# A change to a kernel

A Trainium2 kernel in raw Bass. Each change is traced through the code before it is run; then its result is given, and at the end why.

## The inputs

The reference program's inputs, by name, type and shape:

~~~text
L0_attn_x: float32 [2, 1024, 512]
L0_attn_wq: float32 [512, 4096]
L0_attn_wk: float32 [512, 1024]
L0_attn_wv: float32 [512, 1024]
L0_attn_wo: float32 [4096, 512]
L0_ffn_w12: float32 [1024, 512]
L0_ffn_b12: float32 [1024]
L0_ffn_w3: float32 [512, 512]
L0_ffn_b3: float32 [512]
L0_c: float32 [2, 512]
L0_wmod: float32 [512, 3072]
~~~

## The kernel

This version passes the check below. Parts that the changes do not touch are left out, as marked.

~~~python
from contextlib import ExitStack
import concourse.bass as bass
from concourse import mybir
P = 128
F32 = mybir.dt.float32
F32R = mybir.dt.float32r
U8 = mybir.dt.uint8
ALU = mybir.AluOpType
ACT = mybir.ActivationFunctionType
AX = mybir.AxisListType
EPS = 1e-5
MIN_GATE = 0.25
# ... lines 13 to 35 left out
def adaln_block(nc, x, wq, wk, wv, wo, w12, b12, w3, b3, cond, wmod, cos, sin, x1_spill, out):
    B, SEQ, D = x.shape
    DH = cos.shape[0]
    NKV = wk.shape[1] // DH
    G = wq.shape[1] // DH // NKV
    M = w3.shape[0]
    KT = D // P
    NT = SEQ // P
    CH = 4
    CT = CH * P
    SCALE = float(DH) ** -0.5
    assert (B, NT, KT, G, DH, M, D) == (2, 8, 4, 4, 128, 512, 512)
    STEPS = B * NKV
    with ExitStack() as ctx:
        def sb(name, shape, dt):
            return ctx.enter_context(nc.sbuf_tensor(name, shape, dt))
        def sem(name):
            return ctx.enter_context(nc.semaphore(name))
        base = {}
        def sbr(name, shape, dt):
            base[name] = nc.sbuf_base
            return sb(name, shape, dt)
        def over(name, region, offset, shape, dt):
# ... lines 59 to 65 stand in the diff
        tab = sbr("tab", [P, 2, SEQ], F32)
        bc = sbr("bc", [P, 3, B, D], F32)
        st = sb("st", [P, 5, 512], F32)
        rA = sb("rA", [P, 3, 512], F32)
# ... lines 70 to 72 left out
        pm = sbr("pm", [P, 2, 2, G, P], F32R)
        oT = sbr("oT", [P, 2, G, P], F32R)
        xin = sb("xin", [P, 2, D], F32)
        xh = sbr("xh", [P, 2, D], F32)
        ident = sb("ident", [P, P], F32)
        swapped = sb("swapped", [P, 2, 64], U8)
        modT = sb("modT", [P, 4, KT, B], F32)
# ... lines 80 to 82 left out
        half = sb("half", [P, 1], F32)
        stat = sb("stat", [P, 2, 6], F32)
        hstat = sb("hstat", [P, 6], F32)
        hmv = sb("hmv", [P, 4], F32)
        mv = sb("mv", [P, 2, 4], F32)
        mx = sb("mx", [P, 2, G], F32)
        nb = sb("nb", [P, 2, G], F32)
# ... lines 90 to 116 stand in the diff
             "u_plo", "u_mask", "u_av", "u_ohi", "u_olo", "u_op", "u_y"))
        j_pe, j_act, j_done = sem("j_pe"), sem("j_act"), sem("j_done")
        v_turn, v_half = sem("v_turn"), sem("v_half")
        r_cos, r_sin, r_sum, r_hi = sem("r_cos"), sem("r_sin"), sem("r_sum"), sem("r_hi")
        w_in = [sem(f"w_in{i}") for i in range(5)]
        w_hi, w_lo = sem("w_hi"), sem("w_lo")
        x_in = [sem(f"x_in{i}") for i in range(2)]
        l_stat, l_var, l_rstd, l_norm, l_hi = (sem(n) for n in ("l_stat", "l_var", "l_rstd", "l_norm", "l_hi"))
# ... lines 125 to 140 stand in the diff
            return bass.AP(pS, first, [[1024, P], [512 + step, 2], [256, 2], [1, width]])
        def blocks(q, part):
            return q[:, part].rearrange("p h q -> p (h q)").rearrange("p (t h q) -> p t h q", t=2 * CH, h=G)
        block = ctx.enter_context(nc.Block())
# ... lines 145 to 170 stand in the diff
            if t < 8:
                return x1b[:, t - 4, :]
            return y[:, t - 8, :]
        def ln_dst(L, part):
            if L < NT:
                return hT[:, part, :, L * P:(L + 1) * P]
            return qT[(L // 4) % 2][:, part, :, (L % 4) * P:(L % 4 + 1) * P]
# ... lines 178 to 183 left out
        def _(pe):
# ... lines 185 to 228 left out
            def bank_free(f, per, j, r=None):
                f.wait(j_act, per, j - 1)
                if r is None:
                    f.wait(j_done, per, j - 1)
                elif r:
                    f.wait(r_cos, PER_R, r)
# ... lines 235 to 244 left out
            def turn_v(f, j):
                f.wait(j_act, PER_J, j + 1)
                f.wait(j_done, PER_J, j - 5)
                for t in range(CH):
                    last = nc.tensor.transpose(pXx[:, t * P:(t + 1) * P], rB[:, j % 3, t * P:(t + 1) * P], ident[:])
# ... lines 250 to 262 stand in the diff
                bank_free(Frame(pe, 0), 0, j)
                pe.wait_ge(w_in[W % 5], 16 * (W // 5 + 1))
                for k in range(KT):
                    last = nc.tensor.transpose(pP[j % 2][:, k * P:(k + 1) * P], st[:, W % 5, k * P:(k + 1) * P],
# ... lines 267 to 281 left out
            def slot_late(f, u, b):
                js, second = u // NT, u % NT >= CH
                if u == 5:
# ... lines 285 to 290 stand in the diff
                scores(f, u, b)
                if prev2:
                    p_times_v(f, u - 2, b if u >= 2 else b - 1)
                if prev:
                    trans(f, u - 1)
                jobs()
                if prev2:
                    out_proj(f, u - 2)
                late()
            def weight_pair(u, i):
                if u < NT - 1:
# ... lines 302 to 375 stand in the diff
                        unit_step(f, u, b, lambda: slot_jobs(f, u, b), lambda: slot_late(f, u, b))
                f = Frame(pe, s0 + NKV - 1)
# ... lines 378 to 452 left out
        def _(act):
            def split_weight(f, dst, W, slot):
                f.wait(w_in[slot], 32, 16 * (W // 5 + 1))
                nc.scalar.copy(dst, st[:, slot, :]).then_inc(w_hi, 1)
# ... lines 457 to 472 left out
            def swap(f, j):
                f.wait(j_pe, PER_J, j + 1)
                f.wait(j_done, PER_J, j - 2)
                r = j % 3
                nc.scalar.copy(rB[0:64, r, :], pP[j % 2][64:128, :])
                nc.scalar.copy(rB[64:128, r, :], pP[j % 2][0:64, :]).then_inc(j_act, 1)
            def rope_hi(f, name, ch, j, r):
                f.wait(r_sum, PER_R, r)
                if name == "K":
                    dst, src = kv[:, 0, 0, ch * CT:(ch + 1) * CT], rA[:, j % 3, :]
                else:
                    dst = blocks(qT[ch], 0)[:, :, SLOT[name] - 1, :]
                    src = rA[:, j % 3, :].rearrange("p (t q) -> p t q", q=64)
                nc.scalar.copy(dst, src).then_inc(r_hi, 1)
# ... lines 487 to 490 left out
            def v_hi(f, ch, v):
                f.wait(v_turn, PER_V, v)
                nc.scalar.copy(kv[:, 0, 1, ch * CT:(ch + 1) * CT], pXx[:]).then_inc(v_half, 1)
            def jobs_act(f, u, b, js=0):
# ... lines 495 to 507 left out
                elif t % CH == 2:
                    hi("Q1"), sw("Q2"), sw("Q3")
                else:
# ... lines 511 to 529 stand in the diff
                dst = hT[:, 0, :, i * P:(i + 1) * P] if i < 8 else wp[:, 0, 0:4, (i - 8) * P:(i - 7) * P]
                last = nc.scalar.copy(dst, pP[j % 2][:].rearrange("p (k t) -> p k t", k=KT))
                last.then_inc(j_act, 1)
            def side_act(f, b):
                kind, of = (0, 1) if b == 0 else (2, 0)
# ... lines 535 to 547 left out
            def unit_step(f, u, b, jobs, prev=True, prev2=True, split=True):
# ... lines 549 to 557 left out
                if split and u in (3, 4, 5):
# ... lines 559 to 614 stand in the diff
                    f = Frame(act, s, regs, s0)
# ... lines 616 to 635 left out
            def ff_act(i):
# ... lines 637 to 641 left out
                nc.scalar.activation(pr[:, i % 2].rearrange("p h q -> p (h q)"), bank, ACT.Silu,
                                     bias=b12T[:, mp:mp + 1]).then_inc(f_silu, 1)
# ... lines 644 to 646 left out
                if c == 0 and mp == 0:
# ... lines 648 to 653 stand in the diff
                ff_act(i)
        @block.vector
        def _(dve):
# ... lines 657 to 684 left out
            def rope_cos(f, ch, j):
                f.wait(j_act, PER_J, j + 1)
                f.wait(j_done, PER_J, j - 2)
                nc.vector.tensor_tensor(rA[:, j % 3, :], pP[j % 2][:], tab[:, 0, ch * CT:(ch + 1) * CT],
                                        ALU.mult).then_inc(r_cos, 1)
            def rope_sum(f, j, r):
                f.wait(r_sin, PER_R, r)
                f.wait(r_cos, PER_R, r)
                nc.vector.tensor_tensor(rA[:, j % 3, :], rA[:, j % 3, :], rB[:, j % 3, :], ALU.add
                                        ).then_inc(r_sum, 1)
# ... lines 695 to 703 left out
            def v_lo(f, ch, v):
                f.wait(v_half, PER_V, v)
                nc.vector.tensor_tensor(kv[:, 1, 1, ch * CT:(ch + 1) * CT], pXx[:],
                                        kv[:, 0, 1, ch * CT:(ch + 1) * CT], ALU.subtract).then_inc(j_done, 1)
# ... lines 708 to 732 left out
            def late_dve(f, u, js=0):
                if u % CH == 3:
# ... lines 735 to 745 stand in the diff
                nc.vector.tensor_scalar(mv[:, L % 2, 2:3], mv[:, L % 2, 1:2], EPS, None, ALU.add
# ... lines 747 to 768 stand in the diff
                dst, hi = ((hT[:, a, :, i * P:(i + 1) * P] if i < 8 else wp[:, a, 0:4, (i - 8) * P:(i - 7) * P])
                           for a in (1, 0))
                nc.vector.tensor_tensor(dst, pP[j % 2][:].rearrange("p (k t) -> p k t", k=KT), hi, ALU.subtract
                                        ).then_inc(j_done, 1)
# ... lines 773 to 789 left out
            def split_weight(f, dst, W, slot):
                f.wait(w_hi, PER_W, W + 1)
                nc.vector.tensor_tensor(dst[1], st[:, slot, :], dst[0], ALU.subtract).then_inc(w_lo, 1)
# ... lines 793 to 821 left out
            nc.vector.tensor_tensor(csil[:].rearrange("p k b -> p b k"),
                                    pXx[:, 0:B * KT].rearrange("p (b k) -> p b k", b=B), cT[:, 1], ALU.mult
                                    ).then_inc(s_cdve, 1)
            for a in range(2):
                nc.vector.tensor_copy(swapped[0:64, a, :], rA[0:64, 2, P * a:P * a + 64])
# ... lines 827 to 849 stand in the diff
                                               op1=ALU.mult).then_inc(s_gdve, 1)
# ... lines 851 to 889 stand in the diff
                        unit_step(f, u, b, lambda mid: jobs_dve(f, u, b, mid, js=u // NT),
# ... lines 891 to 908 left out
            p_lo(fl, -1)
# ... lines 910 to 915 stand in the diff
                if i >= 3:
                    dve.wait_ge(f_hi, i - 2)
                    dve.wait_ge(f_lo, i - 2)
                bank = pS[:, 512:1024] if i % 2 == 0 else pAv[:]
# ... lines 920 to 928 left out
            def ff_gate(i):
                dve.wait_ge(f_out, i + 1)
# ... lines 931 to 937 stand in the diff
                if 3 <= i < 11:
# ... lines 939 to 949 left out
        def _(pool):
# ... lines 951 to 976 left out
            def ln_rstd(L):
                pool.wait_ge(l_var, L + 1)
                nc.gpsimd.tensor_tensor(mv[:, L % 2, 3:4], mv[:, L % 2, 2:3], half[:], ALU.pow).then_inc(l_rstd, 1)
# ... lines 980 to 982 left out
            def unit_step(f, u, b, jobs, prev=True):
                if prev:
                    mask(f, u - 1)
                normalise(f, u)
                jobs()
                if u == 4:
                    side_rstd(f)
# ... lines 990 to 996 stand in the diff
                nc.gpsimd.tensor_tensor(y[:, t, :], y[:, t, :], xin[:, xpos[("fin", NT * b + t)] % 2, :],
                                        ALU.add).then_inc(s_fin, 1)
            def spill(t):
                pool.wait_ge(s_fin, t + 1)
                pool.dma_start(x1_spill[t * P:(t + 1) * P, :], y[:, t, :]).then_inc(s_spill[t], 16)
            def clear_y(t):
                pool.wait_ge(s_spill[t], 16)
                pool.memset(y[:, t, :], 0.0).then_inc(s_zero, 1)
            def residual_bias(i):
                if i < NT:
# ... lines 1007 to 1017 stand in the diff
            nc.gpsimd.affine_select(out=rA[:, 2, 0:P], in_=rA[:, 2, 0:P], compare_op=ALU.is_ge, fill=0.0, base=0,
                                    pattern=[[-1, P]], channel_multiplier=1).then_inc(s_const, 1)
            nc.gpsimd.affine_select(out=rA[:, 2, P:2 * P], in_=rA[:, 2, P:2 * P], compare_op=ALU.is_gt, fill=0.0,
                                    base=0, pattern=[[1, P]], channel_multiplier=-1).then_inc(s_const, 1)
            pool.wait_ge(s_const, 5)
# ... lines 1023 to 1044 stand in the diff
                        clear_y(u + 4)
                if b == 1:
# ... lines 1047 to 1067 left out
            finish(fl, -1, 1)
            def ff_residual(i):
# ... lines 1070 to 1075 stand in the diff
                residual_bias(i)
                if i >= 4:
# ... lines 1078 to 1081 left out
        def _(sp):
            def load_piece(f, W, src):
                slot = W % 5
                f.wait(w_lo, PER_W, W - 4)
                f.stand()
                sp.dma_start(st[:, slot, :] if src.shape[-1] == 512 and len(src.shape) == 2 else
                             st[:, slot, :].rearrange("p (k n) -> p k n", k=KT), src).then_inc(w_in[slot], 16)
            def column_piece(w, col):
                return w.rearrange("(k p) n -> p k n", p=P)[:, :, bass.ds(col, DH)]
# ... lines 1091 to 1097 left out
                load_piece(f, W + 5, column_piece(wv, g * DH))
            def load_x(i):
# ... lines 1100 to 1132 stand in the diff
                if b == 1:
                    f.wait(s_zero, 1, 0)
                    f.stand()
                src = x[1, bass.ds(t * P, P), :] if b == 0 else x1_spill[bass.ds(t * P, P), :]
                sp.dma_start(hx[:], src).then_inc(h_in, 16)
# ... lines 1138 to 1146 left out
            for b in range(B):
# ... lines 1148 to 1153 left out
                    store_side(f, b, s - s0)
                f = Frame(sp, s0 + NKV - 1)
# ... lines 1156 to 1177 stand in the diff
                    sp.wait_ge(j_pe, FFN_JOB + i - 5 + 1)
                else:
                    sp.wait_ge(w_lo, W - 4)
# ... lines 1181 to 1186 left out
                    load_x(xpos[("fin", tile)])
                if i == 8:
                    sp.wait_ge(j_done, JB + PER_J * (STEPS - 1) + 5)
                    for t in range(4):
                        sp.wait_ge(s_spill[t], 16)
                    sp.dma_start(x1a[:], x1_spill[0:CT, :].rearrange("(t p) d -> p t d", p=P)
                                 ).then_inc(x1_in[0], 16)
# ... lines 1194 to 1201 stand in the diff
                sp.wait_ge(s_spill[t], 16)
            sp.wait_ge(u_av, PER_U * STEPS)
            sp.dma_start(x1b[:], x1_spill[CT:2 * CT, :].rearrange("(t p) d -> p t d", p=P)).then_inc(x1_in[1], 16)
# ... lines 1205 to 1221 left out
        args.append(nc.dram_tensor(name, a.shape, _mybir.dt.from_np(a.dtype), kind="ExternalInput").ap())
# ... lines 1223 to 1225 left out
    half = dh // 2
# ... lines 1227 to 1235 left out
~~~

## The check

Each version is built for the chip and then run in the instruction-level simulator with its race detector on. The run must end, and the outputs must be finite and agree with the reference within bounds. A version can fail by a data race, a semaphore race, a deadlock, NaN or inf, wrong values, a read of memory that it has not written, or a refusal by the build. The simulator fills memory that was never written with NaN and refuses most reads of bytes that still belong to an earlier tile.

## Change 1, to the kernel above

~~~diff
--- before.py
+++ after.py
@@ -59,7 +59,7 @@
             return nc.alloc_sbuf_tensor_at(name, shape, dt, offset=base[region] + offset)
         hT = sb("hT", [P, 2, KT, SEQ], F32R)
         wp = sb("wp", [P, 2, 6, 512], F32R)
-        wos = sb("wos", [P, 2, G, D], F32R)
+        wos = sbr("wos", [P, 2, G, D], F32R)
         qT = [sbr(f"qT{i}", [P, 2, G, CT], F32R) for i in range(2)]
         kv = sb("kv", [P, 2, 2, SEQ], F32R)
         y = sbr("y", [P, NT, D], F32)
@@ -90,27 +90,28 @@
         sums = sb("sums", [P, 2, G], F32)
         rs = sb("rs", [P, 2, G], F32)
         wm = [over(f"wm{i}", r, o, [P, KT, 512], F32) for i, (r, o) in enumerate(
-            [("qT0", 0), ("qT0", 8192), ("y", 0), ("qT1", 0), ("qT1", 8192), ("y", 8192)])]
-        grow = over("grow", "oT", 0, [B, 2, D], F32)
+            [("qT0", 0), ("qT0", 8192), ("wos", 0), ("qT1", 0), ("qT1", 8192), ("wos", 8192)])]
+        grow = over("grow", "xh", 0, [B, 2, D], F32)
         crow = over("crow", "pT", 0, [B, 2, D], F32)
         gmag = over("gmag", "pm", 0, [B, D], F32)
-        sel = over("sel", "xh", 0, [B, B, P], F32)
         c8 = over("c8", "pm", 7168, [B * KT, P], F32)
         hx = over("hx", "bc", 4096, [P, D], F32)
         hm = over("hm", "bc", 6144, [P, D], F32)
         hs = over("hs", "bc", 8192, [P, 2, KT, P], F32R)
         h_dram = [nc.dram_tensor(f"h_dram{i}", (P, 2, KT, SEQ), F32, kind="Internal").ap() for i in range(B)]
-        g_dram = nc.dram_tensor("g_dram", (1, 2 * B * D), F32, kind="Internal").ap()
+        g_dram = nc.dram_tensor("g_dram", (2, B, D), F32, kind="Internal").ap()
         x1a = over("x1a", "tab", 0, [P, CH, D], F32)
         x1b = over("x1b", "pm", 0, [P, CH, D], F32)
         pS = ctx.enter_context(nc.psum_tensor("pS", [P, 1024], F32))
         pTr, pAv, pOp, pXx, pP0, pP1 = (ctx.enter_context(nc.psum_tensor(n, [P, 512], F32))
                                         for n in ("pTr", "pAv", "pOp", "pXx", "pP0", "pP1"))
         pP = [pP0, pP1]
-        s_const, s_tab, s_b3, s_c = sem("s_const"), sem("s_tab"), sem("s_b3"), sem("s_c")
+        s_const, s_b12, s_c = sem("s_const"), sem("s_b12"), sem("s_c")
+        s_tab = [sem(f"s_tab{i}") for i in range(2)]
         s_wm = [sem(f"s_wm{i}") for i in range(6)]
-        s_cT, s_cact, s_cdve, s_row, s_rowc, s_mod, s_modT, s_gdve, s_gate, s_bc = (sem(n) for n in (
-            "s_cT", "s_cact", "s_cdve", "s_row", "s_rowc", "s_mod", "s_modT", "s_gdve", "s_gate", "s_bc"))
+        s_wmk = [[sem(f"s_wmk{i}{k}") for k in range(KT)] for i in range(2)]
+        s_cT, s_cact, s_cdve, s_row, s_rowc, s_mod, s_modT, s_gdve, s_bias = (sem(n) for n in (
+            "s_cT", "s_cact", "s_cdve", "s_row", "s_rowc", "s_mod", "s_modT", "s_gdve", "s_bias"))
         (u_scores, u_fill, u_merge, u_max, u_nbias, u_exp, u_rsum, u_norm, u_trans, u_phi, u_plo, u_mask, u_av,
          u_ohi, u_olo, u_op, u_y) = (sem(n) for n in (
              "u_scores", "u_fill", "u_merge", "u_max", "u_nbias", "u_exp", "u_rsum", "u_norm", "u_trans", "u_phi",
@@ -125,16 +126,20 @@
         h_in, h_stat, h_var, h_rstd, h_norm, h_tr, h_act, h_hi, h_lo, h_store = (sem(n) for n in (
             "h_in", "h_stat", "h_var", "h_rstd", "h_norm", "h_tr", "h_act", "h_hi", "h_lo", "h_store"))
         h_ld = [sem(f"h_ld{i}") for i in range(2)]
-        g_in = sem("g_in")
+        g_out, ga_in, g_in = sem("g_out"), sem("ga_in"), sem("g_in")
+        x0_in = [sem(f"x0_in{i}") for i in range(NT)]
+        l_tr, l_act, l_dve, l_chunk0, l_chunk1 = (sem(n) for n in ("l_tr", "l_act", "l_dve", "l_chunk0", "l_chunk1"))
         s_gated, s_fin, s_zero = sem("s_gated"), sem("s_fin"), sem("s_zero")
         s_spill = [sem(f"s_spill{i}") for i in range(NT)]
         x1_in = [sem(f"x1_in{i}") for i in range(2)]
         f_pe, f_silu, f_x4, f_hi, f_lo, f_out, f_gated, f_res, f_resb = (sem(n) for n in (
             "f_pe", "f_silu", "f_x4", "f_hi", "f_lo", "f_out", "f_gated", "f_res", "f_resb"))
         s_store = [sem(f"s_store{i}") for i in range(5)]
-        ROW_BLOCK = [0, 1, 2, 5, 3, 4]
-        row_banks = [bank[0:B, :] for bank in (pTr, pAv, pOp, pAv, pTr, pOp)]
-        gate_banks = [pAv[:], pOp[:], pXx[:], pAv[:]]
+        ROW_BLOCK = [0, 1, 3, 4, 2, 5]
+        row_banks = [bank[0:B, :] for bank in (pTr, pAv, pTr, pAv, pOp, pXx)]
+        ln_banks = [pP0[:], pP1[:], pS[:, 0:512], pS[:, 512:1024], pTr[:], pAv[:], pOp[:], pXx[:]]
+        def l_acted(L):
+            return L + 1 if L < 3 else L
         def window(a, hp):
             return 512 * a + 256 * hp
         def halves(first, step, width):
@@ -145,26 +150,18 @@
         SLOT = {"K": 0, "Q0": 1, "Q1": 2, "Q2": 3, "Q3": 4, "V": 5}
         JOBS_OF_U = [("K", "Q0"), ("Q1",), ("Q2", "Q3"), ("V",)]
         PER_J, PER_U, PER_W, PER_R, PER_V = 12, NT, 10, 10, 2
-        JB = 14
+        JB = 6
         def batch_of(s0):
             return s0 // NKV
         LN0, LN_TILES = 14, 8
         FFN_JOB = JB + PER_J * STEPS - 6
-        xseq = [("ln", t) for t in range(NT)] + [("fin", t) for t in range(B * NT)]
+        xseq = [("fin", t) for t in range(B * NT)]
         xpos = {e: i for i, e in enumerate(xseq)}
         def x_arrived(eng, e):
             i = xpos[e]
             eng.wait_ge(x_in[i % 2], 16 * (i // 2 + 1))
         def ln_job(L):
-            if L < 4:
-                return L
-            if L < 8:
-                return 6 + L
             return FFN_JOB + 12 + L - NT
-        def ln_src(L):
-            if L < NT:
-                return xin[:, xpos[("ln", L)] % 2, :]
-            return x1_tile(L)
         def x1_tile(t):
             if t < 4:
                 return x1a[:, t, :]
@@ -250,13 +247,21 @@
                 last.then_inc(v_turn, 1)
             def ln_transpose(L):
                 j = ln_job(L)
-                r = SLOT["Q3"] + 1 if L == 4 else 0
-                bank_free(Frame(pe, 0), 0, j, r)
+                bank_free(Frame(pe, 0), 0, j, 0)
                 pe.wait_ge(l_norm, L + 1)
                 for k in range(KT):
                     last = nc.tensor.transpose(pP[j % 2][:, k * P:(k + 1) * P], xh[:, L % 2, k * P:(k + 1) * P],
                                                ident[:])
                 last.then_inc(j_pe, 1)
+            def first_transpose(L):
+                pe.wait_ge(l_norm, L + 1)
+                if L in (4, 5):
+                    pe.wait_ge(s_rowc, L - 3)
+                if L == 7:
+                    pe.wait_ge(s_modT, 1)
+                for k in range(KT):
+                    last = nc.tensor.transpose(ln_banks[L][:, k * P:(k + 1) * P], y[:, L, k * P:(k + 1) * P], ident[:])
+                last.then_inc(l_tr, 1)
             def weight_transpose(i):
                 j = FFN_JOB + i
                 W = 10 * STEPS + i
@@ -285,6 +290,8 @@
                     side_transpose(f)
                 if u % NT == 7:
                     f.wait(h_act, 1, 1)
+                if u == 3 and b == 0:
+                    pe.wait_ge(s_gdve, 6)
                 if u % CH == 3:
                     turn_v(f, JB + (6 if second else 0) + PER_J * js + SLOT["V"])
             def unit_step(f, u, b, jobs, late=lambda: None, prev=True, prev2=True):
@@ -302,74 +309,74 @@
                     weight_transpose(4 * (u - CH) + i)
             def mod_row(r):
                 w = ROW_BLOCK[r]
-                pe.wait_ge(s_wm[w], 16)
+                if r >= 2:
+                    pe.wait_ge(s_wm[w], 16)
+                if r in (2, 3, 4):
+                    pe.wait_ge(l_act, l_acted(r + 2))
                 if r == 5:
-                    pe.wait_ge(s_gdve, 3)
+                    pe.wait_ge(s_modT, 2)
+                    pe.wait_ge(j_done, 6)
                 for k in range(KT):
+                    if r < 2:
+                        pe.wait_ge(s_wmk[r][k], 16)
                     last = nc.tensor.matmul(row_banks[r], csil[:, k, :], wm[w][:, k, :],
                                             start=(k == 0), stop=(k == KT - 1))
                 last.then_inc(s_row, 1)
-            def mod_columns(kind, copied):
-                for i in range(2):
-                    pe.wait_ge(s_rowc, copied + i)
-                    for k in range(KT):
-                        at = 8 * (kind + i) + 2 * k
-                        last = nc.tensor.transpose(pXx[:, at:at + B], crow[:, i, k * P:(k + 1) * P], ident[0:B, 0:B])
+            def mod_columns(kind):
+                pe.wait_ge(s_rowc, kind + 1)
+                if kind == 2:
+                    pe.wait_ge(l_act, l_acted(7))
+                for k in range(KT):
+                    at = 8 * kind + 2 * k
+                    last = nc.tensor.transpose(pXx[:, at:at + B], crow[:, kind % 2, k * P:(k + 1) * P], ident[0:B, 0:B])
                 last.then_inc(s_mod, 1)
             pe.wait_ge(s_const, 5)
             pe.wait_ge(s_c, 16)
             nc.tensor.transpose(pXx[:, 0:B * KT], c8[:], ident[0:B * KT, 0:B * KT]).then_inc(s_cT, 1)
             pe.wait_ge(s_cdve, 3)
             mod_row(0)
-            ln_transpose(0)
-            ln_transpose(1)
+            first_transpose(0)
+            first_transpose(1)
+            mod_columns(0)
             mod_row(1)
-            mod_columns(0, 1)
-            ln_transpose(2)
-            ln_transpose(3)
+            first_transpose(2)
+            first_transpose(3)
+            mod_columns(1)
+            f0 = Frame(pe, 0)
+            pe.wait_ge(l_chunk0, 4)
+            for name in SLOT:
+                j = SLOT[name]
+                if name == "V":
+                    first_transpose(7)
+                project(f0, name, 0, j, j + 1, j - 1 if j >= 2 else None)
+                if name in ("Q0", "Q1", "Q2"):
+                    first_transpose(3 + j)
             mod_row(2)
-            pe.wait_ge(j_done, 4)
-            f0 = Frame(pe, 0)
-            for name in SLOT:
-                project(f0, name, 0, 4 + SLOT[name], SLOT[name] + 1, SLOT[name] - 1 if SLOT[name] >= 2 else None)
-            mod_row(3)
-            turn_v(f0, 9)
-            ln_transpose(4)
-            ln_transpose(5)
-            mod_row(4)
-            ln_transpose(6)
-            mod_row(5)
-            ln_transpose(7)
-            def gates(pair):
-                for i in (2 * pair, 2 * pair + 1):
-                    if i == 0:
-                        pe.wait_ge(s_gdve, 7)
-                    if i == 2:
-                        pe.wait_ge(s_modT, 2)
-                    if i == 3:
-                        pe.wait_ge(s_bc, 1)
-                    nc.tensor.matmul(gate_banks[i], sel[:, i % 2, :], grow[:, i // 2, :], start=True, stop=True
-                                     ).then_inc(s_gate, 1)
             regs = loop_registers(pe, "pe", (PER_J, PER_U, PER_W, 1))
             for b in range(B):
                 s0 = b * NKV
                 f = Frame(pe, s0)
                 def first_jobs(u):
-                    if b == 0:
-                        if u == 0:
-                            pe.wait_ge(j_done, 10)
-                            mod_columns(2, 3)
-                        gates(u)
-                    if u == 0:
-                        if b == 0:
-                            pe.wait_ge(j_done, ln_job(7) + 1)
-                        else:
-                            pe.wait_ge(h_ld[1], 32)
+                    if b == 0 and u == 0:
+                        mod_row(3)
+                        pe.wait_ge(l_chunk1, 4)
+                    if b == 0 and u == 1:
+                        mod_row(4)
+                    if b == 1 and u == 0:
+                        pe.wait_ge(h_ld[1], 32)
                     slot_jobs(f, u, b)
+                def first_late(u):
+                    if b == 0 and u == 0:
+                        mod_columns(2)
+                        mod_columns(3)
+                        pe.wait_ge(s_modT, 2)
+                        turn_v(f, SLOT["V"])
+                    if b == 0 and u == 1:
+                        mod_row(5)
                 for u in range(2):
-                    unit_step(f, u, b, lambda: first_jobs(u), prev=b > 0 or u > 0, prev2=b > 0)
+                    unit_step(f, u, b, lambda: first_jobs(u), lambda: first_late(u), prev=b > 0 or u > 0, prev2=b > 0)
                 if b == 0:
-                    pe.wait_ge(s_bc, 4)
+                    pe.wait_ge(s_gdve, 3)
                 with nc.tensor.Fori(s0, s0 + NKV - 1) as s:
                     f = Frame(pe, s, regs, s0)
                     for u in range(2, NT + 2):
@@ -511,19 +518,23 @@
                     hi("Q2"), hi("Q3"), v_copy(f, jb + 5), v_hi(f, ch, PER_V * js + (2 if a else 3))
             def ln_act(L):
                 j = ln_job(L)
-                kind, b = (0, 0) if L < NT else (2, 1)
                 act.wait_ge(j_pe, j + 1)
-                if j >= 3:
-                    act.wait_ge(j_done, j - 2)
+                act.wait_ge(j_done, j - 2)
                 for k in range(KT):
                     last = nc.scalar.activation(rA[:, j % 3, k * P:(k + 1) * P], pP[j % 2][:, k * P:(k + 1) * P],
-                                                ACT.Identity, bias=modT[:, kind, k, b:b + 1],
-                                                scale=modT[:, kind + 1, k, b:b + 1])
+                                                ACT.Identity, bias=modT[:, 2, k, 1:2], scale=modT[:, 3, k, 1:2])
                 last.then_inc(j_act, 1)
-                if L < 4:
-                    return
                 act.wait_ge(j_act, j + 1)
                 nc.scalar.copy(ln_dst(L, 0), rA[:, j % 3, :].rearrange("p (k t) -> p k t", k=KT)).then_inc(l_hi, 1)
+            def first_act(L):
+                act.wait_ge(l_tr, L + 1)
+                for k in range(KT):
+                    last = nc.scalar.activation(y[:, L, k * P:(k + 1) * P], ln_banks[L][:, k * P:(k + 1) * P],
+                                                ACT.Identity, bias=modT[:, 0, k, 0:1], scale=modT[:, 1, k, 0:1])
+                last.then_inc(l_act, 1)
+                if L >= 4:
+                    act.wait_ge(l_act, l_acted(L))
+                    nc.scalar.copy(ln_dst(L, 0), y[:, L, :].rearrange("p (k t) -> p k t", k=KT)).then_inc(l_hi, 1)
             def weight_tr_act(i):
                 j = FFN_JOB + i
                 act.wait_ge(j_pe, j + 1)
@@ -559,56 +570,51 @@
                     splits(f, u, b)
             act.dma_start(c8[:], cond.rearrange("b (k p) -> (b k) p", p=P)).then_inc(s_c, 16)
             for i in (0, 1):
-                act.dma_start(wm[i][:], wmod[:, i * D:(i + 1) * D].rearrange("(k p) n -> p k n", p=P)
-                              ).then_inc(s_wm[i], 16)
+                for k in range(KT):
+                    act.dma_start(wm[i][:, k, :], wmod[k * P:(k + 1) * P, i * D:(i + 1) * D]).then_inc(s_wmk[i][k], 16)
             act.wait_ge(s_cT, 1)
             nc.scalar.activation(cT[:, 0].rearrange("p b k -> p (b k)"), pXx[:, 0:B * KT], ACT.Exp, scale=-1.0
                                  ).then_inc(s_cact, 1)
             def row_copy(r, slot):
                 act.wait_ge(s_row, r + 1)
                 nc.scalar.copy(crow[:, slot, :], row_banks[r]).then_inc(s_rowc, 1)
-            def gate_copies(pair):
-                for i in (2 * pair, 2 * pair + 1):
-                    act.wait_ge(s_gate, i + 1)
-                    nc.scalar.copy(bc[:, i // 2, i % 2, :], gate_banks[i]).then_inc(s_bc, 1)
             f0 = Frame(act, 0)
             row_copy(0, 0)
             row_copy(1, 1)
             split_weight(f0, wp[:, 0, 0, :], 0, 0)
             act.wait_ge(s_modT, 1)
-            for L in range(4):
-                ln_act(L)
-            for k in range(1, 6):
-                split_weight(f0, wp[:, 0, k, :], k, k % 5)
+            for L in range(3):
+                first_act(L)
+            split_weight(f0, wp[:, 0, 1, :], 1, 1)
+            split_weight(f0, wp[:, 0, 2, :], 2, 2)
             for name in SLOT:
-                j = 4 + SLOT[name]
-                if name != "V":
-                    swap(f0, j)
-                if name not in ("K",):
-                    prev_name = list(SLOT)[SLOT[name] - 1]
-                    rope_hi(f0, prev_name, 0, j - 1, SLOT[prev_name] + 1)
+                j = SLOT[name]
                 if name == "V":
                     v_copy(f0, j)
-                    v_hi(f0, 0, 1)
-            for L in range(4, 7):
-                ln_act(L)
-            act.wait_ge(s_mod, 1)
-            row_copy(4, 0)
-            ln_act(7)
-            row_copy(5, 1)
+                else:
+                    swap(f0, j)
+                if j:
+                    rope_hi(f0, list(SLOT)[j - 1], 0, j - 1, j)
+                if j < 3:
+                    split_weight(f0, wp[:, 0, j + 3, :], j + 3, (j + 3) % 5)
+                if j >= 2:
+                    first_act(2 + j)
+            row_copy(2, 0)
             regs = loop_registers(act, "act", (PER_J, PER_U, PER_W, PER_V, 32, 1, 16))
             for b in range(B):
                 s0 = b * NKV
                 f = Frame(act, s0)
                 def first_jobs(u):
-                    if b == 0:
-                        gate_copies(u)
+                    if b == 0 and u == 1:
+                        act.wait_ge(s_row, 4)
                     jobs_act(f, u, b)
+                    if b == 0 and u == 0:
+                        row_copy(3, 1)
+                        v_hi(f, 0, 1)
                 for u in range(2):
                     unit_step(f, u, b, lambda: first_jobs(u), prev=s0 > 0 or u > 0, prev2=s0 > 0)
                 if b == 0:
-                    act.wait_ge(s_bc, 6)
-                    act.dma_start(g_dram, bc[0:1, 1:3].rearrange("a g b d -> a (g b d)")).then_inc(h_store, 16)
+                    act.wait_ge(s_row, 6)
                 else:
                     act.wait_ge(s_modT, 2)
                 with nc.scalar.Fori(s0, s0 + NKV - 1) as s:
@@ -648,6 +654,7 @@
                     act.wait_ge(u_op, PER_U * STEPS)
                 x4 = wos if c % 2 == 0 else kv[:].rearrange("p i a (m t) -> p i (a m) t", m=2)
                 nc.scalar.copy(x4[:, 0, mp, :], rB[:, i % 3, :]).then_inc(f_hi, 1)
+            act.wait_ge(s_b12, 16)
             for i in range(16):
                 if 4 <= i < 12:
                     ln_act(4 + i)
@@ -735,11 +742,12 @@
                     a = u % NT < CH
                     v_lo(f, 1 if a else 0, PER_V * js + (2 if a else 3))
             def ln_stats(L):
+                src = y[:, L % NT, :]
                 if L < NT:
-                    x_arrived(dve, ("ln", L))
+                    dve.wait_ge(x0_in[L], 16)
                 else:
                     dve.wait_ge(s_fin, L + 1)
-                nc.vector.bn_stats(stat[:, L % 2, :], ln_src(L)).then_inc(l_stat, 1)
+                nc.vector.bn_stats(stat[:, L % 2, :], src).then_inc(l_stat, 1)
                 dve.wait_ge(l_stat, 2 * L + 1)
                 nc.vector.bn_aggr(mv[:, L % 2, 0:2], stat[:, L % 2, :]).then_inc(l_stat, 1)
                 dve.wait_ge(l_stat, 2 * L + 2)
@@ -747,22 +755,31 @@
                                         ).then_inc(l_var, 1)
             def ln_apply(L):
                 dve.wait_ge(l_rstd, L + 1)
-                if L >= 2:
+                if L >= NT + 2:
                     dve.wait_ge(j_pe, ln_job(L - 2) + 1)
-                nc.vector.tensor_scalar(xh[:, L % 2, :], ln_src(L), mv[:, L % 2, 0:1], mv[:, L % 2, 3:4],
+                src = y[:, L % NT, :]
+                nc.vector.tensor_scalar(src if L < NT else xh[:, L % 2, :], src, mv[:, L % 2, 0:1], mv[:, L % 2, 3:4],
                                         ALU.subtract, ALU.mult).then_inc(l_norm, 1)
-            def ln_norm(L):
-                ln_stats(L)
-                ln_apply(L)
             def ln_lo(L):
                 j = ln_job(L)
-                if L < 4:
-                    dve.wait_ge(j_act, j + 1)
-                    nc.vector.tensor_copy(ln_dst(L, 0), rA[:, j % 3, :].rearrange("p (k t) -> p k t", k=KT)
-                                          ).then_inc(l_hi, 1)
-                dve.wait_ge(l_hi, L + 1)
+                dve.wait_ge(l_hi, L - 3)
                 nc.vector.tensor_tensor(ln_dst(L, 1), rA[:, j % 3, :].rearrange("p (k t) -> p k t", k=KT),
                                         ln_dst(L, 0), ALU.subtract).then_inc(j_done, 1)
+            def first_tile(L):
+                if L == 3:
+                    dve.wait_ge(l_tr, L + 1)
+                    for k in range(KT):
+                        last = nc.vector.tensor_scalar(y[:, L, k * P:(k + 1) * P], ln_banks[L][:, k * P:(k + 1) * P],
+                                                       modT[:, 1, k, 0:1], modT[:, 0, k, 0:1], ALU.mult, ALU.add)
+                    last.then_inc(l_dve, 1)
+                    dve.wait_ge(l_dve, 1)
+                else:
+                    dve.wait_ge(l_act, l_acted(L))
+                done = 2 if L == 3 else 3 + L
+                h = y[:, L, :].rearrange("p (k t) -> p k t", k=KT)
+                nc.vector.tensor_copy(ln_dst(L, 0), h).then_inc(l_dve, 1)
+                dve.wait_ge(l_dve, done)
+                nc.vector.tensor_tensor(ln_dst(L, 1), h, ln_dst(L, 0), ALU.subtract).then_inc(l_chunk0, 1)
             def weight_tr_lo(i):
                 j = FFN_JOB + i
                 dve.wait_ge(j_act, j + 1)
@@ -827,23 +844,32 @@
                 nc.vector.tensor_copy(swapped[64:128, a, :], rA[64:128, 2, P * a + 64:P * a + P]
                                       ).then_inc(s_cdve, 1)
             f0 = Frame(dve, 0)
+            ln_stats(0), ln_stats(1)
             for L in range(4):
-                ln_norm(L)
+                ln_apply(L)
+                if L < 2:
+                    ln_stats(L + 2)
             def mod_out(kind):
-                nc.vector.tensor_copy(modT[:, kind], pXx[:, 8 * kind:8 * kind + 8].rearrange(
-                    "p (k b) -> p k b", k=KT))
-                return nc.vector.tensor_scalar(modT[:, kind + 1], pXx[:, 8 * kind + 8:8 * kind + 16].rearrange(
-                    "p (k b) -> p k b", k=KT), 1.0, None, ALU.add)
-            dve.wait_ge(s_mod, 1)
-            mod_out(0).then_inc(s_modT, 1)
-            split_weight(f0, (wp[:, 0, 0, :], wp[:, 1, 0, :]), 0, 0)
-            for L in range(4):
-                ln_lo(L)
-            for k in range(1, 6):
+                dve.wait_ge(s_mod, 2 * (kind // 2) + 2)
+                at = pXx[:, 8 * kind:8 * kind + 8].rearrange("p (k b) -> p k b", k=KT)
+                if kind % 2 == 0:
+                    nc.vector.tensor_copy(modT[:, kind], at)
+                else:
+                    nc.vector.tensor_scalar(modT[:, kind], at, 1.0, None, ALU.add).then_inc(s_modT, 1)
+            def split_first(k):
                 split_weight(f0, (wp[:, 0, k, :], wp[:, 1, k, :]), k, k % 5)
+            mod_out(0)
+            mod_out(1)
+            dve.wait_ge(s_modT, 1)
+            first_tile(3)
+            split_first(0)
+            for L in range(3):
+                first_tile(L)
+            split_first(1)
+            split_first(2)
             def gate_row(gate):
-                bank, g = row_banks[2 + gate], grow[:, gate, :]
-                dve.wait_ge(s_row, gate + 3)
+                bank, g = row_banks[4 + gate], grow[:, gate, :]
+                dve.wait_ge(s_row, gate + 5)
                 nc.vector.tensor_scalar(g, bank, 0.0, 0.5, ALU.is_ge, ALU.subtract).then_inc(s_gdve, 1)
                 dve.wait_ge(s_gdve, 3 * gate + 1)
                 nc.vector.scalar_tensor_tensor(out=gmag[:], in0=g, scalar=4.0, in1=bank, op0=ALU.mult,
@@ -851,39 +877,38 @@
                 dve.wait_ge(s_gdve, 3 * gate + 2)
                 nc.vector.scalar_tensor_tensor(out=g, in0=gmag[:], scalar=2 * MIN_GATE, in1=g, op0=ALU.max,
                                                op1=ALU.mult).then_inc(s_gdve, 1)
-            gate_row(0)
-            dve.wait_ge(s_tab, 32)
             names = list(SLOT)
+            ln_stats(4)
+            ln_apply(4)
+            dve.wait_ge(s_tab[0], 32)
             for i in range(5):
-                rope_cos(f0, 0, 4 + i)
+                rope_cos(f0, 0, i)
+                if i < 3:
+                    split_first(3 + i)
                 if i:
-                    rope_lo(f0, names[i - 1], 0, 3 + i, i)
-                rope_sum(f0, 4 + i, i + 1)
-                if i in (2, 3):
-                    ln_apply(2 + i)
-                if i in (1, 2):
-                    ln_stats(3 + i)
-            rope_lo(f0, "Q3", 0, 8, 5)
-            v_lo(f0, 0, 1)
-            ln_stats(6), ln_lo(4), ln_apply(6), ln_stats(7), gate_row(1), ln_lo(5), ln_apply(7), ln_lo(6), ln_lo(7)
-            nc.vector.tensor_copy(sel[:], ident[0:B, 0:B].unsqueeze(2).to_broadcast([B, B, P])).then_inc(s_gdve, 1)
+                    rope_lo(f0, names[i - 1], 0, i - 1, i)
+                if i < 3:
+                    ln_stats(5 + i)
+                rope_sum(f0, i, i + 1)
+                if i < 3:
+                    ln_apply(5 + i)
+            rope_lo(f0, "Q3", 0, 4, 5)
+            dve.wait_ge(s_tab[1], 32)
             regs = loop_registers(dve, "dve", (PER_J, PER_U, PER_W, PER_V, 1, 16))
             for b in range(B):
                 s0 = b * NKV
                 f = Frame(dve, s0)
-                def first_jobs(u, mid):
+                def first_late(u):
                     if (b, u) == (0, 0):
-                        dve.wait_ge(s_mod, 2)
-                        mod_out(2).then_inc(s_modT, 1)
-                    jobs_dve(f, u, b, mid)
+                        mod_out(2)
+                        mod_out(3)
+                        v_lo(f, 0, 1)
+                    if (b, u) == (0, 1):
+                        gate_row(0)
+                        gate_row(1)
                 for u in range(2):
-                    unit_step(f, u, b, lambda mid: first_jobs(u, mid), prev=s0 > 0 or u > 0, prev2=s0 > 0)
-                if b == 0:
-                    dve.wait_ge(s_bc, 4)
-                    dve.wait_ge(s_b3, 48)
-                    for i in range(B):
-                        nc.vector.tensor_tensor(bc[:, 2, i, :], bc[:, 2, i, :], bc[:, 1, i, :], ALU.mult
-                                                ).then_inc(s_bc, 1)
+                    unit_step(f, u, b, lambda mid: jobs_dve(f, u, b, mid), lambda: first_late(u), prev=s0 > 0 or u > 0,
+                              prev2=s0 > 0)
                 with nc.vector.Fori(s0, s0 + NKV - 1) as s:
                     f = Frame(dve, s, regs, s0)
                     for u in range(2, NT + 2):
@@ -910,6 +935,7 @@
             add_y(fl, -2, 1)
             result_lo(fl, -1)
             add_y(fl, -1, 1)
+            dve.wait_ge(s_b12, 16)
             def ff_x4(i):
                 mp = i % 4
                 dve.wait_ge(f_silu, i + 1)
@@ -931,7 +957,7 @@
                 if i >= 5:
                     dve.wait_ge(s_store[i % 5], 16 * (i // 5))
                 if i == 0:
-                    dve.wait_ge(g_in, 16)
+                    dve.wait_ge(g_in, 48)
                 nc.vector.tensor_tensor(st[:, i % 5, :], [pOp, pXx][i % 2][:], bc[:, 1, i // 8, :], ALU.mult
                                         ).then_inc(f_gated, 1)
             for i in range(16):
@@ -990,7 +1016,7 @@
             def finish(f, u, b):
                 t = u % NT
                 f.wait(u_y, PER_U, u + 2)
-                pool.wait_ge(s_bc, 2)
+                pool.wait_ge(ga_in, 16)
                 nc.gpsimd.tensor_tensor(y[:, t, :], y[:, t, :], bc[:, 0, b, :], ALU.mult).then_inc(s_gated, 1)
                 x_arrived(pool, ("fin", NT * b + t))
                 pool.wait_ge(s_gated, NT * b + t + 1)
@@ -1007,11 +1033,11 @@
                     pool.wait_ge(x1_in[i // CH], 16)
                 else:
                     pool.wait_ge(l_norm, i + 1)
-                pool.wait_ge(g_in, 16)
+                pool.wait_ge(s_bias, B)
                 nc.gpsimd.tensor_tensor(x1_tile(i), x1_tile(i), bc[:, 2, i // NT, :], ALU.add).then_inc(f_resb, 1)
             pool.memset(ident[:], 0.0).then_inc(s_const, 1)
             pool.memset(rA[:, 2, 0:2 * P], 1.0).then_inc(s_const, 1)
-            pool.memset(half[:], -0.5)
+            pool.memset(half[:], -0.5).then_inc(h_store, 16)
             pool.wait_ge(s_const, 2)
             nc.gpsimd.affine_select(out=ident[:], in_=ident[:], compare_op=ALU.not_equal, fill=1.0, base=0,
                                     pattern=[[-1, P]], channel_multiplier=1).then_inc(s_const, 1)
@@ -1023,22 +1049,33 @@
             for L in range(4):
                 ln_rstd(L)
             f0 = Frame(pool, 0)
-            pool.wait_ge(s_tab, 32)
-            for j in range(4, 9):
+            pool.wait_ge(s_tab[0], 32)
+            def first_lo(L):
+                pool.wait_ge(l_hi, L - 3)
+                nc.gpsimd.tensor_tensor(ln_dst(L, 1), y[:, L, :].rearrange("p (k t) -> p k t", k=KT), ln_dst(L, 0),
+                                        ALU.subtract).then_inc(l_chunk1, 1)
+            for j in range(5):
+                if j < 4:
+                    ln_rstd(4 + j)
                 rope_sin(f0, 0, j)
-                if j in (5, 6):
-                    ln_rstd(j - 1)
-            ln_rstd(6)
-            ln_rstd(7)
-            pool.wait_ge(s_row, 4)
-            pool.memset(y[:, 0:NT // 2], 0.0).then_inc(u_y, 1)
-            pool.memset(y[:, NT // 2:NT], 0.0).then_inc(s_zero, NKV - 1)
+                if j >= 3:
+                    first_lo(1 + j)
+            first_lo(6)
+            first_lo(7)
+            pool.wait_ge(s_tab[1], 32)
+            pool.wait_ge(l_chunk0, 4)
+            pool.wait_ge(l_chunk1, 4)
+            def clear_all():
+                pool.memset(y[:, 0:NT // 2], 0.0).then_inc(u_y, 1)
+                pool.memset(y[:, NT // 2:NT], 0.0).then_inc(s_zero, NKV - 1)
             regs = loop_registers(pool, "pool", (PER_J, PER_U, 1))
             for b in range(B):
                 s0 = b * NKV
                 f = Frame(pool, s0)
                 for u in range(2):
                     unit_step(f, u, b, lambda: jobs_pool(f, u, b), prev=s0 > 0 or u > 0)
+                    if b == 0 and u == 0:
+                        clear_all()
                     if b == 1:
                         finish(f, u - 2, 0)
                         spill(u + 5)
@@ -1070,6 +1107,9 @@
                 pool.wait_ge(f_gated, i + 1)
                 pool.wait_ge(f_resb, i + 1)
                 nc.gpsimd.tensor_tensor(st[:, i % 5, :], st[:, i % 5, :], x1_tile(i), ALU.add).then_inc(f_res, 1)
+            pool.wait_ge(g_in, 48)
+            for i in range(B):
+                nc.gpsimd.tensor_tensor(bc[:, 2, i, :], bc[:, 2, i, :], bc[:, 1, i, :], ALU.mult).then_inc(s_bias, 1)
             for i in range(16):
                 if 3 <= i < 11:
                     ln_rstd(5 + i)
@@ -1100,33 +1140,36 @@
                 kind, t = xseq[i]
                 if i >= 2:
                     before, tb = xseq[i - 2]
-                    sp.wait_ge(l_norm if before == "ln" else s_fin, tb + 1)
+                    sp.wait_ge(s_fin, tb + 1)
                 sp.dma_start(xin[:, i % 2, :], x[t // NT, (t % NT) * P:(t % NT + 1) * P, :]
                              ).then_inc(x_in[i % 2], 16)
-            for i in range(4):
-                load_x(i)
             f0 = Frame(sp, 0)
-            load_piece(f0, 0, column_piece(wk, 0))
+            def load_first(L):
+                sp.dma_start(y[:, L, :], x[0, L * P:(L + 1) * P, :]).then_inc(x0_in[L], 16)
+            def load_tab(ch):
+                at = slice(ch * CT, (ch + 1) * CT)
+                sp.dma_start(tab[:, 0, at], cos[:, at]).then_inc(s_tab[ch], 16)
+                sp.dma_start(tab[:, 1, at], sin[:, at]).then_inc(s_tab[ch], 16)
             def load_wmod(i):
                 sp.dma_start(wm[i][:], wmod[:, i * D:(i + 1) * D].rearrange("(k p) n -> p k n", p=P)
                              ).then_inc(s_wm[i], 16)
-            for h in range(G):
+            for L in range(4):
+                load_first(L)
+            load_piece(f0, 0, column_piece(wk, 0))
+            load_piece(f0, 1, column_piece(wq, 0))
+            load_tab(0)
+            load_first(4), load_first(5)
+            load_piece(f0, 2, column_piece(wq, DH))
+            load_first(6), load_first(7)
+            for h in range(2, G):
                 load_piece(f0, 1 + h, column_piece(wq, h * DH))
-                if h == 1:
-                    load_wmod(ROW_BLOCK[2])
-            sp.dma_start(tab[:, 0, :], cos).then_inc(s_tab, 16)
-            sp.dma_start(tab[:, 1, :], sin).then_inc(s_tab, 16)
-            load_x(4), load_x(5)
             load_piece(f0, 5, column_piece(wv, 0))
-            for i in ROW_BLOCK[3:]:
-                load_wmod(i)
-            for b in range(B):
-                sp.dma_start(bc[:, 2, b, :], b3.rearrange("(a n) -> a n", a=1).broadcast_to([P, D])
-                             ).then_inc(s_b3, 16)
+            load_wmod(ROW_BLOCK[2])
+            load_tab(1)
+            for r in (3, 4, 5):
+                load_wmod(ROW_BLOCK[r])
             sp.dma_start(b12T[:], b12.rearrange("(m p) -> p m", p=P),
-                         allow_slow_non_contiguous=True).then_inc(s_b3, 16)
-            for i in range(6, 8):
-                load_x(i)
+                         allow_slow_non_contiguous=True).then_inc(s_b12, 16)
             def load_side(f, b, t):
                 f.wait(h_store, 16, 16)
                 f.stand()
@@ -1156,22 +1199,27 @@
                 load_wo(f, NKV - 1)
                 load_side(f, b, NKV - 1)
                 if b == 1:
-                    load_x(16), load_x(17)
+                    load_x(8), load_x(9)
                 if b == 0:
+                    sp.wait_ge(s_gdve, 6)
+                    sp.dma_start(g_dram.rearrange("g b d -> b g d"), grow[:]).then_inc(g_out, 16)
+                    sp.wait_ge(g_out, 16)
+                    sp.dma_start(bc[:, 0].rearrange("p b d -> p (b d)"), g_dram[0].rearrange(
+                        "b d -> (b d)").unsqueeze(0).broadcast_to([P, B * D])).then_inc(ga_in, 16)
                     sp.wait_ge(j_pe, JB + PER_J * (NKV - 1))
                     load_h(hT[:, :, :, 0:CT], 0, 0, (0, 1, 2, 3))
-                    load_x(8), load_x(9)
+                    load_x(0), load_x(1)
                     load_piece(f, 10, column_piece(wk, 0))
                     for h in range(G):
                         load_piece(f, 11 + h, column_piece(wq, h * DH))
-                    load_x(10), load_x(11)
+                    load_x(2), load_x(3)
                     load_piece(f, 15, column_piece(wv, 0))
                     sp.wait_ge(j_pe, JB + PER_J * (NKV - 1) + 6)
                     load_h(hT[:, :, :, CT:CT + 3 * P], 0, 1, (4, 5, 6))
-                    load_x(12), load_x(13)
+                    load_x(4), load_x(5)
                     store_side(f, 0, NKV - 1)
                     load_h(hT[:, :, :, CT + 3 * P:SEQ], 0, 1, (7,))
-                    load_x(14), load_x(15)
+                    load_x(6), load_x(7)
             for i in range(12):
                 W = 10 * STEPS + i
                 if W - 5 >= 10 * STEPS:
@@ -1194,8 +1242,11 @@
             store_side(Frame(sp, STEPS - 1), 1, NKV - 1)
             sp.wait_ge(u_scores, PER_U * STEPS)
             load_h(qT[1][:], 1, 1, (4, 5, 6, 7))
-            sp.dma_start(bc[:, 1:3].rearrange("p g b d -> p (g b d)"), g_dram.broadcast_to([P, 2 * B * D])
-                         ).then_inc(g_in, 16)
+            sp.dma_start(bc[:, 1].rearrange("p b d -> p (b d)"), g_dram[1].rearrange(
+                "b d -> (b d)").unsqueeze(0).broadcast_to([P, B * D])).then_inc(g_in, 16)
+            for b in range(B):
+                sp.dma_start(bc[:, 2, b, :], b3.rearrange("(a n) -> a n", a=1).broadcast_to([P, D])
+                             ).then_inc(g_in, 16)
             for tile in (14, 15):
                 load_x(xpos[("fin", tile)])
             for t in range(4, 8):
~~~

### Trace

1. The hunks, in order.
 - Regions: `wos` becomes a named region. `wm2` and `wm5` move from `y` to `wos`, `grow` moves from `oT` to `xh`, `sel` goes. `gmag` stays over `pm` at byte 0.
 - Semaphores: `s_tab` is split, and `s_wmk`, `x0_in`, `l_tr`, `l_act`, `l_dve`, `l_chunk0/1`, `g_out`, `ga_in`, `s_b12`, `s_bias` are new.
 - Rows: `ROW_BLOCK` is permuted and `row_banks` changed. `JB` goes from 14 to 6, and `xseq` loses its "ln" entries.
 - PE: `first_transpose` uses eight banks. Rows 3, 4, 5 and `turn_v` of chunk 0 move into units 0 and 1.
 - ACT: `first_act`, later row copies, `v_hi` in unit 0.
 - DVE: `first_tile`, and both `gate_row` calls in the late part of unit 1.
 - Pool: `first_lo`, `clear_all` after unit 0, `half` memset adds 16 to `h_store`, bias product on Pool.
 - SP: x goes straight into `y`. Gates go through `g_dram` in two loads, and b3 is loaded at the end.

2. Sizes of the overlays. `wos` is 2*4*512*4 = 16384 bytes per partition, so `wm2` at 0 and `wm5` at 8192 (8192 each) fit. `grow` is 2*512*4 = 4096, as is `xh`. `gmag` is 2048 bytes, so it covers `pm` bytes 0 to 2047 on partitions 0 and 1. `pm` is 2*2*4*128*4 = 8192.

3. Row meaning. `ROW_BLOCK = [0, 1, 3, 4, 2, 5]`: rows 2 and 3 give kinds 2 and 3, row 4 gives gate 0 (block 2), row 5 gives gate 1. `gate_row` reads `row_banks[4 + gate]` after `s_row >= gate + 5`. This agrees.

4. Are banks reused too early? Row 2 in pTr waits `l_acted(4)` = 4, row 3 in pAv waits 5, row 4 in pOp waits 6. `l_act` skips L=3, which DVE does, so 4, 5, 6 are exactly L=4, 5, 6. `first_transpose(4)` and `(5)` wait `s_rowc` 1 and 2. L=7 in pXx waits `s_modT` 1. `mod_columns(2)` waits `l_act` 7. The first project into pP0 follows `pe.wait_ge(l_chunk0, 4)`, which covers tiles 0 to 3. All closed.

5. Can the prologue deadlock? DVE trip 0: cos 0, split 3 (ACT splits 3 after swap 0), stats 5, sum 0, apply 5, for which Pool runs `ln_rstd(5)` at its j=1. Trip 1: split 4 follows ACT's `rope_hi` of K, which needs `r_sum` 1, already given. Trip 2: split 5 comes before `first_act(4)`, whose transpose needs `l_norm` 5 from `ln_apply(4)`, issued before the loop. PE's transposes 5, 6, 7 need applies from trips 0, 1, 2. `load_piece` of W=5 needs `w_lo` 1. No cycle.

6. Does `h_store` still count right? The Pool memset supplies the 16 that the old `g_dram` store supplied, and `load_side` waits for it before a side tile starts. The later stores depend on that load, so the first wait is not met by a different increment. `l_hi` is now 4 before L=8, and `ln_lo` waits `L - 3` = 5. Correct.

7. V of chunk 0. `v_lo(f, 0, 1)` is in the late part of unit 0, and row 5 writes pXx after `pe.wait_ge(j_done, 6)`. Five rope_lo increments precede it, so the sixth must be `v_lo`. It would be K of chunk 1 (job 6) if its rope_lo stood in unit 0's jobs. ACT's printed order (`hi("Q1")` in t%4 = 2, one unit after its project), and the `s_row` 4 wait placed at u = 1, suggest the lo parts lag a unit. The bodies of those jobs are left out, so this stays a minor doubt.

8. `wm3` and `wm4` lie in `qT1`. PE reads them in rows 2 and 3 before the chunk 1 jobs, and ACT waits `s_row` 4 in unit 1. `wos` writes are held by ACT's `s_row` 6 before the loop. Closed as far as printed.

9. `y`. `clear_all` follows `l_chunk0 >= 4` and `l_chunk1 >= 4`, the last readers of all eight tiles. `grow` in `xh`: SP waits `s_gdve` 6, stores, waits `g_out` 16, then loads `bc[:, 0]`. Pool waits `ga_in` before `finish`, and DVE's L=8 follows `s_fin`, so `xh` is free by then. The three `g_in` DMAs are waited at their full 48. The `load_x` indices shift by eight, matching `xpos`.

10. `gmag` over `pm`. Previously `gate_row(0)` and `gate_row(1)` ran before unit 0. Now they run in `first_late` for `(b, u) == (0, 1)`. Who else touches `pm` by then? SP waits `u_av, PER_U * STEPS` before loading `x1b`, which lies over `pm`: so `pm` is what `p_times_v` reads. The order of names `u_plo`, `u_mask`, `u_av` and the Pool call `mask(f, u - 1)` make Pool's mask its writer; that body is left out. For unit 0 the mask runs in Pool's unit 1, and PE reads it in unit 2 with `p_times_v(f, u - 2, ...)`.

11. Could DVE's gate rows stand before unit 0's mask? Mask follows `p_lo(0)`, in DVE's unit 1. Pool's unit is mask, normalise, jobs, and DVE's rope_sum waits on Pool's sine. The late part, named after jobs, likely comes after `p_lo(0)` on DVE. `gate_row(1)` further waits `s_row` 6, from PE's late part of unit 1, after `trans(f, 0)`. So the `gmag` writes fall beside or after mask(0).

12. What orders them with mask(0) and with PE's read? `gate_row` waits only `s_row` and `s_gdve`, neither of which says anything of `u_mask` or `u_av`. PE waits `s_gdve` 3 before the loop, which covers gate 0 only. `s_gdve` 6 is waited in `slot_late` at u = 3, after PE's unit 2 read. So `gate_row(1)`'s write of `gmag` is unordered with the `pm` read in unit 2. The Trainium skill's architecture overview says engines run in parallel and are ordered only by semaphores.

13. Does unit 0 use bytes 0 to 2047? They are `pm[:, 0, 0]`, index 0 of both leading dimensions. Constants are built with the causal triangle (`is_ge`) at index 0, the current block, and unit 0 needs that one. A parity buffer would also give unit 0 index 0. An unseen layout could avoid it, but nothing printed does.

14. Weighing: prologue counts, banks and loads close. The V count is a small doubt. The riskiest access is `gmag`, left over `pm` while its use moved into the pipeline. If it collides, the detector meets it as an unordered DVE write against Pool's write or PE's read, ahead of any comparison of values. The forecast is a data race, with the left-out mask body as the main uncertainty.

Verdict before the run: it fails with a data race (chance of passing: 32 in 100).

### Result

The version deadlocked.

~~~text
DeadlockException: Deadlock detected!
simulate(): machine quiescent with 12 timeline(s) still parked — deadlock:
  Core 0: ACT waits for PE, PE waits for DVE, DVE waits for ACT.
  The program has branches, so an instruction said to be still to come may never run.
  Core 0: ACT is stuck at I-3525 (EventSemaphore, just before kernel.py:484): j_pe (Sem145) is 7 and must be >= 8. PE I-282 (Matmult, kernel.py:185) would add 1, but comes 12 instructions after I-270, where PE is stuck; 60 more instructions would add to it.
  Core 0: PE is stuck at I-270 (EventSemaphore, just before kernel.py:183): j_done (Sem147) is 5 and must be >= 6. DVE I-4803 (TensorTensor, kernel.py:713) would add 1, but comes 4 instructions after I-4796, where DVE is stuck; 62 more instructions would add to it.
  Core 0: DVE is stuck at I-4796 (EventSemaphore, just before kernel.py:695): j_act (Sem146) is 7 and must be >
~~~

## Trying a fix

PE waits for `j_done` 6 and has 5; ACT's swap wants `j_pe` 8 and DVE's `rope_cos` `j_act` 8, each having 7. Six chunk 0 jobs plus K of chunk 1 make 7, so all want job 7, Q0. Its bank last held V, job 5, and `bank_free` asks for `j - 1` = 6: `v_lo` of V, kernel.py:713. The change put `turn_v`, `v_hi` and `v_lo` of V behind unit 0's jobs, closing the circle. The repair must run all three before those jobs, after tile 7 has left `pXx`, and keep `mod_columns(2)` behind `v_lo`. Loosening job 7's wait would touch left-out lines. Separately, steps 10 to 12 find `gmag` likely shared with live `pm`; `bc` bytes 0 to 2047 are free until SP has seen `s_gdve` 6.

~~~diff
--- before.py
+++ after.py
@@ -94,5 +94,5 @@
         grow = over("grow", "xh", 0, [B, 2, D], F32)
         crow = over("crow", "pT", 0, [B, 2, D], F32)
-        gmag = over("gmag", "pm", 0, [B, D], F32)
+        gmag = over("gmag", "bc", 0, [B, D], F32)
         c8 = over("c8", "pm", 7168, [B * KT, P], F32)
         hx = over("hx", "bc", 4096, [P, D], F32)
@@ -353,4 +353,6 @@
                     first_transpose(3 + j)
             mod_row(2)
+            pe.wait_ge(l_act, l_acted(7))
+            turn_v(f0, SLOT["V"])
             regs = loop_registers(pe, "pe", (PER_J, PER_U, PER_W, 1))
             for b in range(B):
@@ -368,8 +370,7 @@
                 def first_late(u):
                     if b == 0 and u == 0:
+                        pe.wait_ge(j_done, 6)
                         mod_columns(2)
                         mod_columns(3)
-                        pe.wait_ge(s_modT, 2)
-                        turn_v(f, SLOT["V"])
                     if b == 0 and u == 1:
                         mod_row(5)
@@ -601,4 +602,5 @@
                     first_act(2 + j)
             row_copy(2, 0)
+            v_hi(f0, 0, 1)
             regs = loop_registers(act, "act", (PER_J, PER_U, PER_W, PER_V, 32, 1, 16))
             for b in range(B):
@@ -611,5 +613,4 @@
                     if b == 0 and u == 0:
                         row_copy(3, 1)
-                        v_hi(f, 0, 1)
                 for u in range(2):
                     unit_step(f, u, b, lambda: first_jobs(u), prev=s0 > 0 or u > 0, prev2=s0 > 0)
@@ -894,4 +895,5 @@
                     ln_apply(5 + i)
             rope_lo(f0, "Q3", 0, 4, 5)
+            v_lo(f0, 0, 1)
             dve.wait_ge(s_tab[1], 32)
             regs = loop_registers(dve, "dve", (PER_J, PER_U, PER_W, PER_V, 1, 16))
@@ -903,5 +905,4 @@
                         mod_out(2)
                         mod_out(3)
-                        v_lo(f, 0, 1)
                     if (b, u) == (0, 1):
                         gate_row(0)
~~~

PE turns V after ACT has read tile 7, ACT's `v_hi` and DVE's `v_lo` follow in their prologues, and `j_done` reaches 6 before job 7 is asked for. `mod_columns(2)` then reuses `pXx` behind that count, and row 5 still waits for `s_modT` 2. `gmag` meets no other printed user of its new bytes before SP's gate load. The left-out unit bodies may hide another circle or an unordered access, since the first run ended in unit 0; a pass is somewhat likelier than not. Chance of passing: 62 in 100.

The patched version passed the check.

The pass confirms that the cycle is gone: the patch cures it and keeps both gate rows in unit 1. It takes back the move of V's hand-off into unit 0. The three calls need not precede all of unit 0's jobs, and `j_done` need not be 6 when PE asks for job 7: what job 7's wait needs is that none of the three stands behind job 7 on its engine and that `v_lo` makes the sixth increment. By the printed lines they could also stand in unit 0, ahead of the job calls of PE, ACT and DVE. "would touch left-out lines": `bank_free` is printed; the call is left out. The `gmag` hunk rests on left-out bodies, as does the claim that its new bytes are free; neither was tested alone. The patched version was not run on a chip.

## Why change 1 failed

The rule that decides the case is printed in `bank_free`: without an `r`, a job may refill its bank only when `f.wait(j_done, per, j - 1)` is met, so the hand-off of the job two earlier has to be issued first on every engine. `unit_step` calls `jobs()` before `late()`. The earlier kernel was protected by `turn_v(f0, 9)`, `v_hi` and `v_lo` in the prologue. A chip would hang too: the Trainium skill's page on debugging hangs names unsatisfiable semaphore waits as a cause.

The trace in hindsight. Step 5 asked about deadlock but walked only the prologue and closed with "No cycle". Unit 0, where three V actions had been moved, was not walked. Step 7 had the key fact, "the sixth must be `v_lo`", but used it only to guard `pXx` and did not apply it to the bank wait of PE's own job 7.

Step 4's "All closed" covered the row and first-transpose banks, not the bank that V leaves. Step 14 ranked the `gmag` race first, although the gate rows come in unit 1, after the point where PE, ACT and DVE park. The first run ended before them, and the patched version had already moved `gmag`, so neither run confirms or refutes that race.

To carry over. When a job's last hand-off is moved later in the engines' orders, find the next job that waits for its count, here the one that reuses its bank. Check that each engine issues its part of the hand-off before it issues or waits on that job, starting with the unit where the move landed.
